# A change to a kernel

A Trainium2 kernel in raw Bass. Each change is traced through the code before it is run; then its result is given, and at the end why.

## The inputs

From the reference program:

~~~python
kernel_name = 'mk_gnn_ffn_d1_gnn_r32_0107b0'
~~~

The reference program's inputs, by name, type and shape:

~~~text
x: float32 [625, 256]
src: int32 [20000]
dst: int32 [20000]
L0_gnn_W0: float32 [512, 256]
L0_gnn_b0: float32 [256]
L0_gnn_W1: float32 [512, 256]
L0_gnn_b1: float32 [256]
L0_gnn_W2: float32 [512, 256]
L0_gnn_b2: float32 [256]
L0_gnn_Wf: float32 [1024, 256]
L0_gnn_bf: float32 [256]
L0_ffn_Wg: float32 [256, 8]
L0_ffn_bg: float32 [8]
L0_ffn_W1: float32 [8, 256, 512]
L0_ffn_b1: float32 [8, 512]
L0_ffn_W2: float32 [8, 512, 256]
L0_ffn_b2: float32 [8, 256]
~~~

## The kernel

This version passes the check below. Parts that the changes do not touch are left out, as marked.

~~~python
import concourse.bass as bass
from concourse import mybir
from contextlib import ExitStack
import numpy as np
NODES = 625
EDGES = 20000
D = 256
LEVELS = 3
EXPERTS = 8
HID = 512
EPS = 1e-5
P = 128
NT = -(-NODES // P)
# ... lines 14 to 19 stand in the diff
ET = EDGES // EP
EH = 2
EQ = ET // EH
assert EP * ET == EDGES and EQ * EH == ET and EQ <= P
CT = 4
UNITS = ET // CT
UNROLL = 8
# ... lines 27 to 30 left out
CHUNKS = UNROLL + 2 * (UNITS - UNROLL)
# ... lines 32 to 45 left out
AW = NPAD + WD
# ... lines 47 to 60 left out
def build(nc, x, src, dst, W, B, Wf, bf, Wg, bg, W1, b1, W2, b2, out):
# ... lines 62 to 65 left out
    AX = mybir.AxisListType
    ds = bass.ds
    ctx = ExitStack()
    with ctx:
        def sb(name, shape, dt, scope=ctx):
            return scope.enter_context(nc.sbuf_tensor(name, shape, dt))
        def sem(name):
            return ctx.enter_context(nc.semaphore(name))
# ... lines 74 to 77 left out
        x_sb = sb("x_sb", [P, NT, D], f32)
        x1_sb = sb("x1_sb", [P, NT, D], f32)
        ident = sb("ident", [P, P], f32)
        ones_sq = sb("ones_sq", [P, P], f32r)
# ... lines 82 to 85 left out
        std = sb("std", [P, NT], f32)
        rstd = sb("rstd", [P, NT], f32)
        var_eps = sb("var_eps", [P, NT], f32)
# ... lines 89 to 96 left out
        z0 = sb("z0", [P, KC, NPAD], f32, gnn)
# ... lines 98 to 103 left out
        w_stage = sb("w_stage", [P, 3, KC, D], f32, gnn)
        w_hi = sb("w_hi", [P, 2, KC, 3 * D], f32r, gnn)
        w_lo = sb("w_lo", [P, 2, KC, 3 * D], f32r, gnn)
        b_level = sb("b_level", [P, LEVELS - 1, D], f32, gnn)
        b0_col = sb("b0_col", [P, KC], f32, gnn)
        a_f = sb("a_f", [P, NT, AW], f32, gnn)
        a_hi = sb("a_hi", [P, NT, AW], f32r, gnn)
        cnt_f = sb("cnt_f", [P, NPAD], f32, gnn)
# ... lines 112 to 116 left out
        ys_hi = sb("ys_hi", [P, NT, D], f32r, gnn)
        ys_lo = sb("ys_lo", [P, NT, D], f32r, gnn)
        xn = x1_sb
        src_nat = sb("src_nat", [EQ, EH, EP], i32, gnn)
        dst_nat = sb("dst_nat", [EQ, EH, EP], i32, gnn)
# ... lines 122 to 124 left out
        edge_key = sb("edge_key", [EP, ET], f32, gnn)
        edge_rel = sb("edge_rel", [EP, 2, ET], i16, gnn)
        span = sb("span", [EQ, 2], f32, gnn)
        span_diag = sb("span_diag", [EQ, 2, EQ], f32, gnn)
# ... lines 129 to 196 left out
        bank = [ctx.enter_context(nc.psum_tensor(f"bank{i}", [P, 512], f32)) for i in range(2)]
        cnt_ps = ctx.enter_context(nc.psum_tensor("cnt_ps", [P, 1024], f32))
        bank += [cnt_ps[:, 0:512], cnt_ps[:, 512:1024]]
        bank += [ctx.enter_context(nc.psum_tensor("bank4", [P, 512], f32))]
        g_ps = [ctx.enter_context(nc.psum_tensor(f"g_ps{i}", [P, 512], f32)) for i in range(3)]
# ... lines 202 to 206 left out
        x_in = sem("x_in")
        small_in = sem("small_in")
        w_in = [sem(f"w_in{l}") for l in range(LEVELS + 1)]
# ... lines 210 to 215 left out
        w_split = sem("w_split")
# ... lines 217 to 224 left out
        span_ready = sem("span_ready")
        span_ps = sem("span_ps")
        span_read = sem("span_read")
        max_read = sem("max_read")
        edge_t_done = sem("edge_t_done")
        edge_col_done = sem("edge_col_done")
        edge_key_done = sem("edge_key_done")
        tables = sem("tables")
        base_ready = sem("base_ready")
# ... lines 234 to 239 stand in the diff
        gen_zeroed = sem("gen_zeroed")
        gen_base = sem("gen_base")
        gen_turn = sem("gen_turn")
# ... lines 243 to 250 left out
        var_ready = sem("var_ready")
        std_ready = sem("std_ready")
        rstd_ready = sem("rstd_ready")
        rstd_rough = sem("rstd_rough")
# ... lines 255 to 259 left out
        own0_ready = sem("own0_ready")
        own0_scaled = sem("own0_scaled")
        z0_ready = sem("z0_ready")
# ... lines 263 to 265 left out
        a_written = sem("a_written")
        meta_ready = sem("meta_ready")
        a_added = sem("a_added")
        cnt_done = sem("cnt_done")
        cnt_read = sem("cnt_read")
        rdeg_ready = sem("rdeg_ready")
        b0_in = sem("b0_in")
# ... lines 273 to 277 left out
        ys_ready = sem("ys_ready")
        z_done = sem("z_done")
# ... lines 280 to 309 left out
        x1_stored = sem("x1_stored")
# ... lines 311 to 313 left out
        HALVES = [(0, 3 * P), (3 * P, NPAD)]
        Z_OUT = [(h, c) for h in range(2) for c in range(KC)]
        def part(i):
            (h, c) = Z_OUT[i]
            return slice(HALVES[h][0], min(HALVES[h][1], USED)), c
        def xn_bank(i):
            (a, b) = HALVES[Z_OUT[i][0]]
            return (bank[2], bank[3], bank[4], g_ps[0])[i][:, 0:b - a]
# ... lines 322 to 327 stand in the diff
        def ys_bank(l, t):
            return bank[(4, 2, 3, 2, 3)[t] if l == 0 else (4, 2, 3)[t % 3]][:, 0:D]
        COLS = [slice(0, SPLIT), slice(SPLIT, NPAD)]
        def gather_ps(h):
            return (bank[0], g_ps[1])[h][:, 0:D].rearrange("p (k s) -> p k s", k=KC)
# ... lines 333 to 336 left out
        def experts_of(kind, a, b):
            _, ids = nc.values_load_multi_w_load_instructions(
# ... lines 339 to 370 left out
        def edge_cols(a):
            return bank[3 + a][0:EP, 0:ET].rearrange("p (j q) -> p q j", j=EH)
# ... lines 373 to 375 left out
        def _(sp):
            def load_weights(l):
                if l < LEVELS:
                    sp.dma_start(w_stage[:, 0:2, :, :],
                                 W[l].rearrange("(h k p) d -> p h k d", h=2, k=KC)).then_inc(w_in[l], 16)
                sp.dma_start(w_stage[:, 2, :, :],
                             Wf[l * D:(l + 1) * D, :].rearrange("(k p) d -> p k d", k=KC)).then_inc(w_in[l], 16)
            sp.dma_start(dst_nat[:], dst.rearrange("(q j e) -> q j e", j=EH, e=EP)).then_inc(dst_in, 16)
# ... lines 384 to 390 stand in the diff
            sp.dma_start(b0_col[:], B[0].rearrange("(k p) -> p k", k=KC), allow_slow_non_contiguous=True)\
                .then_inc(b0_in, 16)
            sp.dma_start(wg_sb[:], Wg.rearrange("(k p) e -> p k e", k=KC)).then_inc(ffn_w_in, 16)
            sp.dma_start(bg_bc[:], bg.partition_broadcast(P)).then_inc(ffn_w_in, 16)
            for e in range(EXPERTS):
# ... lines 396 to 402 stand in the diff
                    sp.wait_ge(ut_ready, 4)
                    sp.wait_ge(consts, 9)
                    for e in range(EXPERTS):
                        sp.dma_start(b1_bc[:, e, :], b1[e].partition_broadcast(P)).then_inc(b1_in, 16)
                    sp.dma_start(b2_bc[:], b2.rearrange("e d -> (e d)").partition_broadcast(P)
                                 .rearrange("p (e d) -> p e d", e=EXPERTS)).then_inc(b2_in, 16)
# ... lines 409 to 415 stand in the diff
            sp.dma_start(x2_rows[NPAD:, :], x2_f[:, 0, :]).then_inc(x2_stored, 16)
            sp.wait_ge(experts_ready, 2)
            more = pairs(sp)
            is_odd = odd_tile(sp)
            for h in range(2):
                sp.wait_ge(x_got[h], more * 16 + 16)
            sp.wait_ge(scattered, more * 32 + is_odd * 16 + FIXED * 16)
            sp.sem_inc(all_scattered, 1)
        @block.gpsimd
        def _(pool):
            n = [0]
            def chain(ins):
                n[0] += 1
                ins.then_inc(pool_chain, 1)
                pool.wait_ge(pool_chain, n[0])
            pool.memset(x_sb[:, NT - 1, :], 0.0).then_inc(x_zeroed, 1)
# ... lines 432 to 462 left out
            def split_weights(l):
                r = l % 2
                pool.wait_ge(w_in[l], 32 if l < LEVELS else 16)
                if l >= 2:
                    pool.wait_ge(z_done, 4 * (l - 1))
                    pool.wait_ge(g_added, l - 1)
                parts = [(2, w_stage[:, 2, :, :])]
                if l < LEVELS:
                    chain(pool.tensor_tensor(w_stage[:, 0, :, :], w_stage[:, 0, :, :], w_stage[:, 1, :, :], ALU.subtract))
                    parts = [(0, w_stage[:, 1, :, :]), (1, w_stage[:, 0, :, :]), (2, w_stage[:, 2, :, :])]
                for i, part in parts:
                    pool.tensor_copy(w_hi[:, r, :, i * D:(i + 1) * D], part).then_inc(pool_chain, 1)
                    n[0] += 1
                pool.wait_ge(pool_chain, n[0])
                for i, part in parts:
                    pool.tensor_tensor(w_lo[:, r, :, i * D:(i + 1) * D], part,
                                       w_hi[:, r, :, i * D:(i + 1) * D].bitcast(f32), ALU.subtract)\
                        .then_inc(pool_chain, 1)
                    n[0] += 1
                pool.wait_ge(pool_chain, n[0])
                pool.sem_inc(w_split, 1)
            pool.wait_ge(span_read, 2)
            pool.wait_ge(max_read, 2)
            pool.wait_ge(consts, 5)
            lo, hi = span_bc[0:1, 0, :], span_bc[0:1, 1, :]
            chain(pool.tensor_tensor(over[:], hi, limit[:], ALU.subtract))
            chain(pool.tensor_tensor(flags[:, 0:CHUNKS], over[:], lo, ALU.subtract))
            chain(pool.tensor_tensor(flags[:, CHUNKS:2 * CHUNKS - 2], hi[:, 0:CHUNKS - 2], lo[:, 2:], ALU.subtract))
            pool.tensor_scalar(flags[:, 2 * CHUNKS - 2:], lo[:, SPLIT_CHUNK:SPLIT_CHUNK + 2], -1.0,
                               float(SPLIT - 1), ALU.mult, ALU.add).then_inc(flagged, 1)
            pool.wait_ge(xn_ready, NT)
# ... lines 494 to 503 stand in the diff
            split_weights(3)
            pool.wait_ge(x1_ready, NT)
            small = dict(allow_small_or_imprecise_dtypes=True)
# ... lines 507 to 511 left out
            pool.affine_select(out=iota_e[:], in_=iota_e[:], compare_op=ALU.is_ge, fill=-1.0, base=NODES - 1,
# ... lines 513 to 526 left out
            def scatter(b, rows):
                pool.indirect_dma_start(
                    out=out, out_offset=bass.IndirectOffsetOnAxis(ap=rows, axis=0),
# ... lines 530 to 536 stand in the diff
                pool.wait_ge(y_ready, s + 1)
                scatter(s % 4, row_of[:, s:s + 1])
                if AHEAD + s < FIXED + 4:
# ... lines 540 to 564 left out
        def _(act):
# ... lines 566 to 569 left out
            def key_table(g):
                w = TURN_W[g]
                act.copy(turn_keys(g), count_key[:, :, 0:w].unsqueeze(3).broadcast_to((P, NT, w, CT)))\
                    .then_inc(tables, 1)
# ... lines 574 to 576 left out
            act.copy(edge_nat[:, 0, :, :], lo_nat[:]).then_inc(edge_nat_done, 1)
# ... lines 578 to 580 left out
            act.copy(edge_rel[:, 0, :].rearrange("p (q j) -> p q j", j=EH), edge_cols(0)).then_inc(edge_col_done, 1)
# ... lines 582 to 584 left out
            def chunk_starts(a):
                _, starts = nc.values_load_multi_w_load_instructions(
                    base_i[0:1, a:a + 8], engines=(mybir.EngineType.Activation,), min_val=0, max_val=NODES - 1,
                    skip_runtime_bounds_check_because="the least of a chunk's node numbers, which are below NODES")
                return starts
            def write_pair(g, a, starts):
                for k in (a, a + 1):
                    act.wait_ge(pane_done, k + 1)
                    if k >= 2:
                        act.wait_ge(a_written, k - 1)
                    act.copy((a_hi, a_f)[k % 2][:, :, ds(starts[k - a], TURN_W[g])],
                             pane(k).rearrange("p (n w) -> p n w", n=NT)).then_inc(a_written, 1)
            def write_chunks(g, a, b):
                for a in range(a, b, 8):
# ... lines 599 to 610 stand in the diff
            def w_upper(i):
                act.copy(w_hi[:, 0, :, i * D:(i + 1) * D], w_stage[:, (1, 0, 2)[i], :, :]).then_inc(w_hi_done, 1)
            def ht_upper(i):
                (h, c) = Z_OUT[i]
                act.wait_ge(xn_t_done, i + 1)
                a, b = HALVES[h]
                act.copy(ht_hi[:, c, a:b], xn_bank(i)).then_inc(ht_hi_done, 1)
            def own0_out(i):
                cols, c = part(i)
                act.wait_ge(own0_ps, i + 1)
                act.activation(z0[:, c, cols], own0_bank(i), ACT.Identity, bias=b0_col[:, c:c + 1])\
                    .then_inc(own0_ready, 1)
            def ys_upper(l, t):
                if l:
                    act.wait_ge(ys_f_ready, (l - 1) * NT + t + 1)
                    act.copy(ys_hi[:, t, :], ys_f[:, t, :]).then_inc(ys_hi_done, 1)
# ... lines 627 to 651 stand in the diff
                    write_pair(g, chunks_before(u) + 2 * j, starts[2 * j:2 * j + 2])
                return starts[4:]
# ... lines 654 to 677 stand in the diff
                    act.wait_ge(gen_written, turn * UNROLL + (c + 2))
                    act.wait_ge(gen_done, turn * UNROLL + (c + 1))
                    act.copy(a_f[:, :, ds(start, WD)], gen_pane(c)).then_inc(gen_written, 1)
            act.wait_ge(meta_ready, 1)
            with act.If(general(act) > 0):
                act.sem_inc(gen_written, 2)
                act.wait_ge(gen_ready, 1)
                with act.Fori(0, pass_count(act)) as v:
                    act.wait_ge(gen_base, v + 1)
                    act.sem_inc(pass_begun, 1)
# ... lines 688 to 693 stand in the diff
                    if l == 0:
                        act.wait_ge(z0_ready, i + 1)
                    else:
                        act.wait_ge(z_done, 4 * l + i + 1)
                    act.activation(ut_hi[:, c, cols], z0[:, c, cols] if l == 0 else z_bank(i), ACT.Relu)\
                        .then_inc(ut_hi_done, 1)
                if l < LEVELS - 1:
# ... lines 701 to 706 left out
            act.wait_ge(var_ready, 2)
            act.activation(std[:], var_eps[:], ACT.Sqrt).then_inc(std_ready, 1)
# ... lines 709 to 747 left out
        def _(dve):
# ... lines 749 to 754 left out
            def chain(ins):
                mark(ins)
                wait_marked()
# ... lines 758 to 769 left out
            def read_span(a, op, done):
                dve.tensor_reduce(span_bc[:, a, 0:UNROLL], span_cols(a)[:, 0:2 * UNROLL].rearrange("p (c h) -> p c h", h=2),
                                  AX.X, op).then_inc(done, 1)
                dve.tensor_copy(span_bc[:, a, UNROLL:], span_cols(a)[:, 2 * UNROLL:]).then_inc(done, 1)
# ... lines 774 to 780 left out
            dve.wait_ge(span_ps, 1)
# ... lines 782 to 788 left out
            def hot_pair(b):
                u, w = 2 * b, TURN_W[2 * b // UNROLL]
                if u >= RING:
                    dve.wait_ge(pane_done, chunks_before(u - RING + 2))
                rel = edge_rel[:, :, u * CT:(u + 2) * CT].rearrange("p a (c i) -> p a c i", i=CT)
                dve.tensor_tensor(hot_lo[:, u % RING:u % RING + 2, :, :],
                                  iota_lo[0:EP].unsqueeze(1).broadcast_to((EP, 2, P, CT)),
                                  rel[:, 0].unsqueeze(2).broadcast_to((EP, 2, P, CT)), ALU.is_equal)
                dve.tensor_tensor(hot_keys(u, 2),
                                  turn_keys(u // UNROLL)[0:EP].rearrange("p n w i -> p (n w) i").unsqueeze(1)
                                  .broadcast_to((EP, 2, NT * w, CT)),
                                  rel[:, 1].unsqueeze(2).broadcast_to((EP, 2, NT * w, CT)), ALU.is_equal)\
                    .then_inc(hot_made, 2)
            dve.wait_ge(tables, 2)
            dve.wait_ge(edge_col_done, 2)
# ... lines 804 to 815 stand in the diff
            for t in range(NT):
# ... lines 817 to 852 stand in the diff
            def ys_lower(l, t):
                dve.wait_ge(ys_hi_done, l * NT + t + 1)
                if l == 0:
                    dve.tensor_tensor(ys_lo[:, t, :], ys_bank(l, t), ys_hi[:, t, :].bitcast(f32),
                                      ALU.subtract).then_inc(ys_ready, 1)
                else:
                    dve.tensor_tensor(ys_lo[:, t, :], ys_f[:, t, :], ys_hi[:, t, :].bitcast(f32), ALU.subtract)\
                        .then_inc(ys_ready, 1)
            def ys_full(l, t):
                dve.wait_ge(ys_done, l * NT + t + 1)
                dve.scalar_tensor_tensor(ys_f[:, t, :], ys_bank(l, t), rdeg_col[:, t:t + 1], b_level[:, l - 1, :],
                                         ALU.mult, ALU.add).then_inc(ys_f_ready, 1)
            def add_halves(h, ready):
                dve.wait_ge(a_written, ready)
# ... lines 867 to 886 stand in the diff
                                  edge_key[:].rearrange("p (c i) -> p c i", i=CT),
                                  gen_span[0:EP, 0, :].unsqueeze(2).broadcast_to((EP, UNITS, CT)), ALU.subtract)
                dve.tensor_copy(gen_base_i, gen_span[0:1, 0, :]).then_inc(gen_base, 1)
# ... lines 890 to 904 left out
            with dve.If(general(dve) > 0):
# ... lines 906 to 911 left out
                dve.tensor_tensor(gen_width, gen_span[0:1, 1, :], gen_span[0:1, 0, :], ALU.subtract).then_inc(gen_step, 1)
                dve.wait_ge(gen_step, 5)
                dve.tensor_reduce(widest, gen_width, AX.X, ALU.max).then_inc(gen_step, 1)
# ... lines 915 to 917 left out
                dve.tensor_reduce(passes, needed, AX.X, ALU.add).then_inc(gen_step, 1)
                dve.wait_ge(gen_step, 8)
                dve.memset(a_f[:], 0.0).then_inc(gen_zeroed, 1)
# ... lines 921 to 923 left out
                dve.wait_ge(edge_key_done, 1)
                with dve.Fori(0, pass_count(dve)) as v:
# ... lines 926 to 931 left out
                        gen_hot_turn(v * TURNS + g, g)
                    dve.tensor_scalar(gen_span[:, 0, :], gen_span[:, 0, :], float(WD), float(NPAD),
# ... lines 934 to 950 stand in the diff
                dve.scalar_tensor_tensor(ut_lo[:, c, cols], z0[:, c, cols] if l == 0 else z_bank(i), 0.0,
# ... lines 952 to 969 stand in the diff
            dve.wait_ge(rdeg_ready, 1)
            dve.wait_ge(bf_added, 16)
            dve.wait_ge(small_in, 16 * (LEVELS - 1))
            dve.wait_ge(g_added, 1)
            for t in range(NT):
                dve.tensor_tensor(x1_sb[:, t, :], g_tile(t), x_sb[:, t, :], ALU.add).then_inc(x_added, 1)
            for l in range(1, LEVELS):
# ... lines 977 to 986 left out
            for t in range(NT):
                same_bank = [u for u in range(NT) if u // 2 == t // 2]
                dve.wait_ge(g_done, same_bank[-1] + 1)
                dve.scalar_tensor_tensor(x1_sb[:, t, :], g_tile(t), rdeg_col[:, t:t + 1], x1_sb[:, t, :],
                                         ALU.mult, ALU.add).then_inc(x1_ready, 1)
# ... lines 992 to 1133 left out
        def _(pe):
# ... lines 1135 to 1151 left out
            def ys_product(l, t):
                r, cols, o = l % 2, slice(t * P, (t + 1) * P), ys_bank(l, t)
                (hi, lo) = (ht_hi, ht_lo) if l == 0 else (ut_hi, ut_lo)
                for k in range(KC):
                    last = exact3(o, (hi[:, k, cols], lo[:, k, cols]),
                                  (w_hi[:, r, k, 0:D], w_lo[:, r, k, 0:D]), k == 0, k == KC - 1)
                last.then_inc(ys_done, 1)
            def own0_product(i):
                cols, c = part(i)
                m = slice(D + c * P, D + (c + 1) * P)
                for k in range(KC):
                    last = exact3(own0_bank(i), (w_hi[:, 0, k, m], w_lo[:, 0, k, m]),
                                  (ht_hi[:, k, cols], ht_lo[:, k, cols]), k == 0, k == KC - 1)
                last.then_inc(own0_ps, 1)
            def g_product(l, t, hi, lo, first=False):
                r, cols = l % 2, slice(t * P, (t + 1) * P)
# ... lines 1168 to 1172 left out
            def sum_unit(u):
                if u % 2 == 0:
                    pe.wait_ge(hot_made, u + 2)
                for k, i0, n_i in chunks_of(u):
                    if k >= PANES:
                        pe.wait_ge(a_written, k - PANES + 1)
                    for i in range(i0, i0 + n_i):
                        last = pe.matmul(pane(k), hot_lo[:, u % RING, :, i], hot_keys(u)[:, 0, :, i],
                                         start=i == i0, stop=i == i0 + n_i - 1, skip_group_check=True)
                    last.then_inc(pane_done, 1)
            def sum_turn(g):
                for u in range(g * UNROLL, (g + 1) * UNROLL):
                    sum_unit(u)
            for u in range(UNROLL // 2):
                sum_unit(u)
            pe.wait_ge(span_ready, 2)
            pe.matmul(span_cols(1), ones_sq[0:EQ, :].bitcast(f32), span_diag[:, 1, :], start=True, stop=True)\
                .then_inc(span_ps, 1)
# ... lines 1191 to 1203 stand in the diff
                    last = pe.transpose(xn_bank(i)[:, t * P - a:(t + 1) * P - a], xn[:, t, c * P:(c + 1) * P], ident[:])
                last.then_inc(xn_t_done, 1)
# ... lines 1206 to 1235 stand in the diff
                    pe.wait_ge(gen_written, turn * UNROLL + (c + 1))
                    if c % GRING == 0:
                        pe.wait_ge(gen_hot, turn * UNROLL + (c + GRING))
                    for i in range(CT):
                        last = pe.matmul(bank[c % 2][:, 0:NT * WD], hot_lo[:, c % GRING, :, i],
                                         gen_keys()[:, c % GRING, :, i], start=i == 0, stop=False, skip_group_check=True)
                    last.then_inc(gen_free, 1)
                    pe.wait_ge(gen_written, turn * UNROLL + (c + 2))
                    pe.matmul(gen_pane(c), ident[:], a_f[:, :, ds(start, WD)], start=False, stop=True,
                              skip_group_check=True).then_inc(gen_done, 1)
            pe.wait_ge(meta_ready, 1)
            is_general = general(pe)
            with pe.If(is_general > 0):
                pe.sem_inc(gen_free, GRING)
                pe.wait_ge(gen_ready, 1)
                with pe.Fori(0, pass_count(pe)) as v:
                    pe.wait_ge(gen_base, v + 1)
                    pe.sem_inc(pass_begun, 1)
# ... lines 1254 to 1282 stand in the diff
                    exact3(z_bank(i), (w_hi[:, l % 2, k, D + c * P:D + (c + 1) * P],
                                       w_lo[:, l % 2, k, D + c * P:D + (c + 1) * P]),
                           (ut_hi[:, k, cols], ut_lo[:, k, cols]), k == 0, False)
            def add_h(l):
                for t in range(NT):
                    step = g_product(l, t, ut_hi, ut_lo, l == 1)
# ... lines 1289 to 1298 stand in the diff
                    own_part(l, 1)
                    for t in range(NT):
                        if t == 1:
# ... lines 1302 to 1304 left out
                        ys_product(l, t)
                    pe.wait_ge(ys_f_ready, (l - 1) * NT + 3)
                    own_part(l, 3)
                    pe.wait_ge(x_added, NT)
                    add_h(l)
                    pe.wait_ge(ys_f_ready, l * NT)
# ... lines 1311 to 1331 stand in the diff
                g_product(LEVELS, t, ut_hi, ut_lo).then_inc(g_done, 1)
            pe.wait_ge(ffn_w_in, 16 * (2 + 2 * EXPERTS))
            for k in range(KC):
                last = pe.matmul(bank[2][:, 0:EXPERTS], ones_sq[:].bitcast(f32), wg_sb[:, k, :], start=k == 0,
                                 stop=k == KC - 1, skip_group_check=True)
# ... lines 1337 to 1342 left out
            def gate(t):
                pe.wait_ge(xc_t_ready, t + 1)
                o = bank[4][:, t * EXPERTS:(t + 1) * EXPERTS]
                for k in range(KC):
                    last = pe.matmul(o, xc_t[:, k, t * P:(t + 1) * P], wg_sb[:, k, :], start=k == 0, stop=k == KC - 1,
                                     skip_group_check=True)
# ... lines 1349 to 1363 left out
            pe.matmul(before, tri_bf[:], both_bf[:].rearrange("p t e -> p (t e)"), start=True, stop=False,
                      skip_group_check=True)
# ... lines 1366 to 1368 left out
            for t in range(NT):
                last = pe.matmul(total, ones_bf[:], both_bf[:, t, :], start=False, stop=t == NT - 1,
                                 skip_group_check=True)
# ... lines 1372 to 1461 left out
~~~

## The check

Each version is built for the chip and then run in the instruction-level simulator with its race detector on. The run must end, and the outputs must be finite and agree with the reference within bounds. A version can fail by a data race, a semaphore race, a deadlock, NaN or inf, wrong values, a read of memory that it has not written, or a refusal by the build. The simulator fills memory that was never written with NaN and refuses most reads of bytes that still belong to an earlier tile. The race detector takes semaphore waits and drains, with what follows from them, as order. Queue order serves between TensorE's matmuls and transposes, except in the row-tile case below; on another engine it does not order a compute instruction's write after an earlier compute instruction's read, whatever the distance. It also counts as data races, when nothing orders them, two engines on one PSUM bank and 32-partition quadrant, reads included; two matmuls from different row tiles of one tiling mode into one bank and quadrant; and two Pool instructions in which different Q7 cores both read or both write the same 16 partitions, the cores being counted from each operand's start partition. A wait on an engine's compute instruction covers its earlier compute instructions. Most reads of SBUF or PSUM bytes last written under another tensor's name are refused, padding included.

## Change 1, to the kernel above

~~~diff
--- before.py
+++ after.py
@@ -14,6 +14,7 @@
 NPAD = NT * P
 USED = NODES + NODES % 2
 LAST = NODES - (NT - 1) * P
+EVEN = LAST // 16 * 16
 KC = D // P
 HC = HID // P
 EP = 125
@@ -234,6 +235,8 @@
         a_zeroed = sem("a_zeroed")
         w_diffed = sem("w_diffed")
         w_hi_done = sem("w_hi_done")
+        w1_diffed = sem("w1_diffed")
+        w1_hi_done = sem("w1_hi_done")
         hot_made = sem("hot_made")
         pane_done = sem("pane_done")
         gen_ready = sem("gen_ready")
@@ -322,6 +325,12 @@
         def z_bank(i):
             cols, _ = part(i)
             return bank[i][:, 0:cols.stop - cols.start]
+        def z0_bank(i):
+            cols, _ = part(i)
+            return (bank[2], bank[3], bank[0], bank[1])[i][:, 0:cols.stop - cols.start]
+        def cnt_bank(h):
+            (a, b) = HALVES[h]
+            return g_ps[h][:, 0:b - a]
         def own0_bank(i):
             cols, _ = part(i)
             return (g_ps[0], bank[4])[i % 2][:, 0:cols.stop - cols.start]
@@ -384,7 +393,8 @@
             sp.dma_start(src_nat[:], src.rearrange("(q j e) -> q j e", j=EH, e=EP)).then_inc(src_in, 16)
             sp.wait_ge(x_zeroed, 1)
             sp.dma_start(x_sb[:, 0:NT - 1, :], x_rows).then_inc(x_in, 16)
-            sp.dma_start(x_sb[0:LAST, NT - 1, :], x[(NT - 1) * P:NODES, :]).then_inc(x_in, 16)
+            sp.dma_start(x_sb[0:EVEN, NT - 1, :], x[(NT - 1) * P:(NT - 1) * P + EVEN, :]).then_inc(x_in, 16)
+            sp.dma_start(x_sb[EVEN:LAST, NT - 1, :], x[(NT - 1) * P + EVEN:NODES, :]).then_inc(x_in, 16)
             load_weights(0)
             for l in range(1, LEVELS):
                 sp.dma_start(b_level[:, l - 1, :], B[l].partition_broadcast(P)).then_inc(small_in, 16)
@@ -396,7 +406,7 @@
                 sp.dma_start(w1_sb[:, e, :, :], W1[e].rearrange("(k p) h -> p k h", k=KC)).then_inc(ffn_w_in, 16)
                 sp.dma_start(w2_sb[:, e, :, :], W2[e].rearrange("(k p) d -> p k d", k=HC)).then_inc(ffn_w_in, 16)
             for l in range(1, LEVELS + 1):
-                sp.wait_ge(w_split, l)
+                sp.wait_ge(w_split, l + 1)
                 load_weights(l)
                 if l == 2:
                     sp.wait_ge(g_added, 1)
@@ -409,7 +419,8 @@
             sp.wait_ge(x1_ready, NT)
             sp.dma_start(out[0:(NT - 1) * P, :].rearrange("(t p) d -> p t d", p=P), x1_sb[:, 0:NT - 1, :])\
                 .then_inc(x1_stored, 16)
-            sp.dma_start(out[(NT - 1) * P:NODES, :], x1_sb[0:LAST, NT - 1, :]).then_inc(x1_stored, 16)
+            sp.dma_start(out[(NT - 1) * P:(NT - 1) * P + EVEN, :], x1_sb[0:EVEN, NT - 1, :]).then_inc(x1_stored, 16)
+            sp.dma_start(out[(NT - 1) * P + EVEN:NODES, :], x1_sb[EVEN:LAST, NT - 1, :]).then_inc(x1_stored, 16)
             sp.dma_start(out[SPARE:, :], x1_sb[:, 0, :]).then_inc(x1_stored, 16)
             sp.wait_ge(x2_f_done, NT)
             sp.dma_start(x2_rows[0:NPAD, :].rearrange("(t p) d -> p t d", p=P), x2_f[:]).then_inc(x2_stored, 16)
@@ -494,10 +505,19 @@
             pool.dma_start(x_sb[:], bf.unsqueeze(0).unsqueeze(0).broadcast_to((P, NT, D)), accum_op=ALU.add)\
                 .then_inc(bf_added, 16)
             pool.wait_ge(a_added, 2 * NT)
+            pool.wait_ge(w_in[1], 32)
+            pool.tensor_tensor(w_stage[:, 0, :, :], w_stage[:, 0, :, :], w_stage[:, 1, :, :], ALU.subtract)\
+                .then_inc(w1_diffed, 1)
+            for i, n_hi in ((0, 1), (1, 3), (2, 3)):
+                pool.wait_ge(w1_hi_done, n_hi)
+                if i == 1:
+                    pool.wait_ge(w1_diffed, 1)
+                last = pool.tensor_tensor(w_lo[:, 1, :, i * D:(i + 1) * D], w_stage[:, (1, 0, 2)[i], :, :],
+                                          w_hi[:, 1, :, i * D:(i + 1) * D].bitcast(f32), ALU.subtract)
+            last.then_inc(w_split, 1)
             pool.iota(iota_key.rearrange("p (n w) i -> p n w i", n=NT),
                       pattern=[[KEY, NT], [1, WD], [0, CT]], base=0, channel_multiplier=0,
                       allow_small_or_imprecise_dtypes=True).then_inc(consts, 1)
-            split_weights(1)
             split_weights(2)
             pool.iota(iota_pos[:], pattern=[[1, P], [0, 2 * NT]], base=0, channel_multiplier=0,
                       allow_small_or_imprecise_dtypes=True).then_inc(pos_ready, 1)
@@ -530,7 +550,7 @@
                     in_=y_sb[:, b, :], in_offset=None, compute_op=ALU.add).then_inc(scattered, 16)
             for s in range(2, AHEAD):
                 gather(s, row_of[:, s:s + 1])
-            pool.wait_ge(x1_stored, 48)
+            pool.wait_ge(x1_stored, 64)
             for s in range(FIXED):
                 if s:
                     pool.wait_ge(scattered, s * 16)
@@ -599,12 +619,6 @@
                     starts = chunk_starts(a)
                     for k in range(a, a + 8, 2):
                         write_pair(g, k, starts[k - a:k - a + 2])
-            write_chunks(0, 0, 8)
-            key_table(2)
-            act.wait_ge(edge_col_done, 3)
-            act.copy(edge_key[:].rearrange("p (q j) -> p q j", j=EH), edge_cols(1)).then_inc(edge_key_done, 1)
-            act.wait_ge(var_ready, 1)
-            act.activation(std[:], var_eps[:], ACT.Sqrt).then_inc(std_ready, 1)
             def xn_row(t):
                 act.activation(xn[:, t, :], x_sb[:, t, :], ACT.Identity, bias=shift[:, t:t + 1], scale=rstd[:, t:t + 1])\
                     .then_inc(xn_ready, 1)
@@ -627,25 +641,45 @@
                     return
                 act.wait_ge(ys_done, t + 1)
                 act.copy(ys_hi[:, t, :], ys_bank(l, t)).then_inc(ys_hi_done, 1)
-            write_chunks(1, 8, 16)
+            starts = chunk_starts(0)
+            write_pair(0, 0, starts[0:2])
+            write_pair(0, 2, starts[2:4])
+            act.wait_ge(var_ready, 1)
+            act.activation(std[:], var_eps[:], ACT.Sqrt).then_inc(std_ready, 1)
+            write_pair(0, 4, starts[4:6])
+            key_table(2)
+            write_pair(0, 6, starts[6:8])
+            act.wait_ge(edge_col_done, 3)
+            act.copy(edge_key[:].rearrange("p (q j) -> p q j", j=EH), edge_cols(1)).then_inc(edge_key_done, 1)
+            act.wait_ge(w_in[0], 32)
+            w_upper(0)
+            starts = chunk_starts(8)
+            for j in range(4):
+                write_pair(1, 8 + 2 * j, starts[2 * j:2 * j + 2])
+            starts = chunk_starts(16)
+            write_pair(1, 16, starts[0:2])
             act.wait_ge(rstd_ready, 1)
-            xn_row(0)
-            starts = chunk_starts(16)
-            for j in range(4):
-                write_pair(1, 16 + 2 * j, starts[2 * j:2 * j + 2])
-                xn_row(1 + j)
+            for t in range(NT):
+                xn_row(t)
+                if t == 1:
+                    write_pair(1, 18, starts[2:4])
+                if t == 3:
+                    write_pair(1, 20, starts[4:6])
             key_table(3)
             act.wait_ge(w_diffed, 1)
+            w_upper(1)
+            write_pair(1, 22, starts[6:8])
             starts = chunk_starts(24)
-            for j in range(4):
-                write_pair(2, 24 + 2 * j, starts[2 * j:2 * j + 2])
-                if j < 3:
-                    w_upper(j)
+            write_pair(2, 24, starts[0:2])
+            ht_upper(0)
+            write_pair(2, 26, starts[2:4])
+            ht_upper(1)
+            w_upper(2)
+            write_pair(2, 28, starts[4:6])
+            ht_upper(2)
+            write_pair(2, 30, starts[6:8])
+            ht_upper(3)
             key_table(4)
-            starts = chunk_starts(32)
-            for j in range(4):
-                write_pair(2, 32 + 2 * j, starts[2 * j:2 * j + 2])
-                ht_upper(j)
             def write_units(g, u):
                 starts = chunk_starts(chunks_before(u))
                 for j in range(2):
@@ -654,24 +688,31 @@
             def write_rest(g, u, starts):
                 for j in range(2):
                     write_pair(g, chunks_before(u) + 2 * j, starts[2 * j:2 * j + 2])
+            rest = write_units(2, 20)
+            ys_upper(0, 0)
+            write_rest(2, 22, rest)
+            ys_upper(0, 1)
+            act.wait_ge(b0_in, 16)
             rest = write_units(3, 24)
+            ys_upper(0, 2)
             write_rest(3, 26, rest)
-            ys_upper(0, 0)
+            own0_out(0)
             rest = write_units(3, 28)
-            act.wait_ge(b0_in, 16)
-            ys_upper(0, 1)
-            own0_out(0)
+            ys_upper(0, 3)
             write_rest(3, 30, rest)
-            ys_upper(0, 2)
+            own0_out(1)
             rest = write_units(4, 32)
-            own0_out(1)
-            ys_upper(0, 3)
+            ys_upper(0, 4)
             write_rest(4, 34, rest)
             own0_out(2)
             rest = write_units(4, 36)
-            ys_upper(0, 4)
+            own0_out(3)
             write_rest(4, 38, rest)
-            own0_out(3)
+            def w1_upper(i):
+                act.copy(w_hi[:, 1, :, i * D:(i + 1) * D], w_stage[:, (1, 0, 2)[i], :, :]).then_inc(w1_hi_done, 1)
+            act.wait_ge(w_in[1], 32)
+            w1_upper(0)
+            w1_upper(2)
             def gen_write_turn(turn, g):
                 for c in range(UNROLL):
                     start = gen_start(act, g * UNROLL + c)
@@ -688,6 +729,13 @@
                     with act.Fori(0, TURNS) as g:
                         gen_write_turn(v * TURNS + g, g)
                 act.drain().then_inc(gen_complete, 1)
+            act.wait_ge(cnt_done, 1)
+            for h in (1, 0):
+                if h == 0:
+                    act.wait_ge(own0_scaled, 2)
+                act.copy(cnt_f[:, slice(*HALVES[h])], cnt_bank(h)).then_inc(cnt_read, 1)
+            act.wait_ge(w1_diffed, 1)
+            w1_upper(1)
             for l in range(LEVELS):
                 for i in range(4):
                     cols, c = part(i)
@@ -804,12 +852,7 @@
             hot_pair(0)
             relative_keys(UNROLL * CT, UNROLL, CHUNKS)
             hot_pair(1)
-            chain(dve.tensor_reduce(span[:, 1:2], dst_nat[:], AX.XY, ALU.max))
-            dve.tensor_scalar(span_diag[:, 1, :], ident[0:EQ, 0:EQ], span[:, 1:2], None, ALU.mult)\
-                .then_inc(span_ready, 1)
-            hot_pair(2)
-            hot_pair(3)
-            dve.wait_ge(x_in, 32)
+            dve.wait_ge(x_in, 48)
             for t in range(NT):
                 last = dve.bn_stats(stats[:, t, :], x_sb[:, t, :])
             chain(last)
@@ -817,36 +860,47 @@
                 last = dve.bn_aggr(mv[:, t, :], stats[:, t, :])
             chain(last)
             dve.tensor_scalar(var_eps[:], mv[:, :, 1], EPS, None, ALU.add).then_inc(var_ready, 1)
+            chain(dve.tensor_reduce(span[:, 1:2], dst_nat[:], AX.XY, ALU.max))
+            dve.tensor_scalar(span_diag[:, 1, :], ident[0:EQ, 0:EQ], span[:, 1:2], None, ALU.mult)\
+                .then_inc(span_ready, 1)
+            hot_pair(2)
+            dve.wait_ge(std_ready, 1)
+            dve.reciprocal(rstd[:], std[:]).then_inc(rstd_rough, 1)
+            hot_pair(3)
+            dve.wait_ge(span_ps, 2)
+            read_span(1, ALU.max, max_read)
             dve.wait_ge(tables, 3)
             dve.wait_ge(edge_col_done, 3)
             hot_pair(4)
-            dve.wait_ge(std_ready, 1)
-            dve.reciprocal(rstd[:], std[:]).then_inc(rstd_rough, 1)
-            dve.wait_ge(span_ps, 2)
-            read_span(1, ALU.max, max_read)
-            hot_pair(5)
-            hot_pair(6)
             dve.wait_ge(w_in[0], 32)
             dve.tensor_tensor(w_stage[:, 0, :, :], w_stage[:, 0, :, :], w_stage[:, 1, :, :], ALU.subtract)\
                 .then_inc(w_diffed, 1)
-            hot_pair(7)
-            dve.wait_ge(tables, 4)
-            hot_pair(8)
-            hot_pair(9)
-            hot_pair(10)
-            for i in range(3):
+            hot_pair(5)
+            hot_pair(6)
+            def w_lower(i):
                 dve.wait_ge(w_hi_done, i + 1)
-                last = dve.tensor_tensor(w_lo[:, 0, :, i * D:(i + 1) * D], w_stage[:, (1, 0, 2)[i], :, :],
+                return dve.tensor_tensor(w_lo[:, 0, :, i * D:(i + 1) * D], w_stage[:, (1, 0, 2)[i], :, :],
                                          w_hi[:, 0, :, i * D:(i + 1) * D].bitcast(f32), ALU.subtract)
-            last.then_inc(w_split, 1)
-            hot_pair(11)
-            dve.wait_ge(tables, 5)
-            hot_pair(12)
-            for i in range(4):
+            def ht_lower(i):
                 (a, b), c = HALVES[Z_OUT[i][0]], Z_OUT[i][1]
                 dve.wait_ge(ht_hi_done, i + 1)
                 dve.tensor_tensor(ht_lo[:, c, a:b], xn_bank(i), ht_hi[:, c, a:b].bitcast(f32),
                                   ALU.subtract).then_inc(ht_ready, 1)
+            hot_pair(7)
+            dve.wait_ge(tables, 4)
+            w_lower(0)
+            hot_pair(8)
+            hot_pair(9)
+            w_lower(1).then_inc(w_split, 1)
+            ht_lower(0)
+            ht_lower(1)
+            hot_pair(10)
+            ht_lower(2)
+            ht_lower(3)
+            hot_pair(11)
+            dve.wait_ge(tables, 5)
+            hot_pair(12)
+            w_lower(2).then_inc(w_split, 1)
             dve.wait_ge(flagged, 1)
             chain(dve.tensor_reduce(meta[:], flags[:], AX.X, ALU.max))
             dve.tensor_scalar(meta_i[:], meta[:], 0.0, None, ALU.is_ge).then_inc(meta_ready, 1)
@@ -867,20 +921,20 @@
                 for u in range(NT):
                     dve.tensor_tensor(a_hi[:, u, COLS[h]], a_hi[:, u, COLS[h]].bitcast(f32), a_f[:, u, COLS[h]],
                                       ALU.add).then_inc(a_added, 1)
+            ys_lower(0, 0)
             hot_pair(13)
+            ys_lower(0, 1)
             hot_pair(14)
+            ys_lower(0, 2)
             hot_pair(15)
-            ys_lower(0, 0)
             dve.wait_ge(tables, 6)
             hot_pair(16)
-            ys_lower(0, 1)
+            ys_lower(0, 3)
             hot_pair(17)
-            ys_lower(0, 2)
             add_halves(0, SPLIT_CHUNK)
             hot_pair(18)
-            ys_lower(0, 3)
+            ys_lower(0, 4)
             hot_pair(19)
-            ys_lower(0, 4)
             add_halves(1, CHUNKS)
             def gen_windows():
                 dve.tensor_tensor(edge_rel[:, 1, :].rearrange("p (c i) -> p c i", i=CT),
@@ -934,17 +988,18 @@
                                       ALU.add, ALU.min).then_inc(gen_moved, 1)
                     dve.wait_ge(gen_moved, v + 1)
             dve.wait_ge(cnt_done, 1)
-            dve.tensor_copy(cnt_f[:], cnt_ps[:, 0:NPAD]).then_inc(cnt_read, 1)
-            dve.wait_ge(cnt_read, 1)
             def scale_own0(i):
                 cols, c = part(i)
                 dve.wait_ge(own0_ready, i + 1)
-                dve.tensor_tensor(z0[:, c, cols], z0[:, c, cols], cnt_f[:, cols], ALU.mult).then_inc(own0_scaled, 1)
+                if i == 2:
+                    dve.wait_ge(cnt_read, 1)
+                dve.tensor_tensor(z0[:, c, cols], z0[:, c, cols],
+                                  cnt_bank(Z_OUT[i][0])[:, 0:cols.stop - cols.start], ALU.mult).then_inc(own0_scaled, 1)
             def add_gathered(i):
                 cols, c = part(i)
                 dve.wait_ge(own0_scaled, i + 1)
                 dve.wait_ge(z_done, i + 1)
-                dve.tensor_tensor(z0[:, c, cols], z0[:, c, cols], z_bank(i), ALU.add).then_inc(z0_ready, 1)
+                dve.tensor_tensor(z0[:, c, cols], z0[:, c, cols], z0_bank(i), ALU.add).then_inc(z0_ready, 1)
             def ut_lower(l, i):
                 cols, c = part(i)
                 dve.wait_ge(ut_hi_done, 4 * l + i + 1)
@@ -952,18 +1007,17 @@
                                          ut_hi[:, c, cols].bitcast(f32), ALU.max, ALU.subtract).then_inc(ut_ready, 1)
             for i in range(4):
                 scale_own0(i)
-            add_gathered(0)
+            for i in range(4):
+                add_gathered(i)
+            ut_lower(0, 0)
+            ut_lower(0, 1)
+            dve.wait_ge(cnt_read, 2)
             mark(dve.tensor_tensor(diag[:], cnt_f[:].rearrange("p (t m) -> p t m", t=NT),
                                    ident[:].unsqueeze(1).broadcast_to((P, NT, P)), ALU.mult))
-            add_gathered(1)
-            ut_lower(0, 0)
-            ut_lower(0, 1)
-            add_gathered(2)
+            ut_lower(0, 2)
+            ut_lower(0, 3)
             wait_marked()
             mark(dve.tensor_reduce(deg_col[:], diag[:], AX.X, ALU.add))
-            add_gathered(3)
-            ut_lower(0, 2)
-            ut_lower(0, 3)
             wait_marked()
             chain(dve.tensor_scalar(deg_col[:], deg_col[:], 1.0, None, ALU.max))
             dve.reciprocal(rdeg_col[:], deg_col[:]).then_inc(rdeg_ready, 1)
@@ -1191,13 +1245,12 @@
             for u in range(UNROLL // 2, UNROLL):
                 sum_unit(u)
             sum_turn(1)
-            for u in range(16, 20):
-                sum_unit(u)
             pe.wait_ge(span_read, 2)
             pe.wait_ge(max_read, 2)
             pe.wait_ge(edge_col_done, 3)
             pe.wait_ge(edge_key_done, 1)
-            for i, (h, c) in enumerate(Z_OUT):
+            def xn_transposes(i):
+                h, c = Z_OUT[i]
                 a, b = HALVES[h]
                 for t in range(a // P, b // P):
                     pe.wait_ge(xn_ready, t + 1)
@@ -1206,30 +1259,58 @@
             def sum_pair(u):
                 sum_unit(u)
                 sum_unit(u + 1)
-            for u in range(20, 28, 2):
-                sum_pair(u)
+            sum_pair(16)
+            xn_transposes(0)
+            xn_transposes(1)
+            sum_pair(18)
+            xn_transposes(2)
+            xn_transposes(3)
+            sum_pair(20)
             pe.wait_ge(w_split, 1)
             pe.wait_ge(ht_ready, 4)
             ys_product(0, 0)
+            sum_pair(22)
+            ys_product(0, 1)
+            sum_pair(24)
+            ys_product(0, 2)
+            sum_pair(26)
+            own0_product(0)
             sum_pair(28)
-            ys_product(0, 1)
-            own0_product(0)
-            sum_pair(30)
-            ys_product(0, 2)
-            sum_pair(32)
-            pe.wait_ge(ys_ready, 1)
-            own0_product(1)
             pe.wait_ge(ys_ready, 2)
             ys_product(0, 3)
+            sum_pair(30)
+            own0_product(1)
+            sum_pair(32)
+            pe.wait_ge(ys_ready, 3)
+            ys_product(0, 4)
             sum_pair(34)
             pe.wait_ge(own0_ready, 1)
             own0_product(2)
             sum_pair(36)
-            pe.wait_ge(ys_ready, 3)
-            ys_product(0, 4)
-            sum_pair(38)
             pe.wait_ge(own0_ready, 2)
             own0_product(3)
+            def degrees(h, ones, a_t):
+                cols = slice(*HALVES[h])
+                for u in range(NT):
+                    pe.wait_ge(a_added, h * NT + u + 1)
+                    yield pe.matmul(cnt_bank(h), ones, a_t[:, u, cols], start=u == 0, stop=u == NT - 1,
+                                    skip_group_check=True)
+            def gathered_sum(o, i, y_parts, a_t, first):
+                cols, c = part(i)
+                m = slice(c * P, (c + 1) * P)
+                for u in range(NT):
+                    for y in y_parts:
+                        step = pe.matmul(o, y[:, u, m], a_t[:, u, cols],
+                                         start=first and u == 0 and y is y_parts[0],
+                                         stop=u == NT - 1 and y is y_parts[-1], skip_group_check=True)
+                return step
+            pe.wait_ge(own0_ready, 3)
+            for _ in degrees(0, ones_sq[:], a_hi):
+                pass
+            pe.wait_ge(ys_ready, NT)
+            gathered_sum(z0_bank(0), 0, [ys_hi, ys_lo], a_hi, True)
+            sum_pair(38)
+            gathered_sum(z0_bank(1), 1, [ys_hi, ys_lo], a_hi, True)
             def gen_sum_turn(turn, g):
                 for c in range(UNROLL):
                     start = gen_start(pe, g * UNROLL + c)
@@ -1254,29 +1335,17 @@
                     with pe.Fori(0, TURNS) as g:
                         gen_sum_turn(v * TURNS + g, g)
                 pe.wait_ge(gen_complete, 1)
-            pe.wait_ge(ys_ready, NT)
-            parts = [slice(0, 512), slice(512, NPAD)]
-            def degrees(ones, a_t):
-                for u in range(NT):
-                    pe.wait_ge(a_added, NT + u + 1)
-                    for cols in parts:
-                        last = pe.matmul(cnt_ps[:, cols], ones, a_t[:, u, cols], start=u == 0, stop=u == NT - 1,
-                                         skip_group_check=True)
+            pe.wait_ge(a_written, CHUNKS)
+            with pe.If(is_general > 0):
+                for h in range(2):
+                    for last in degrees(h, ones_sq[:].bitcast(f32), a_f):
+                        pass
                 last.then_inc(cnt_done, 1)
-            with pe.If(is_general > 0):
-                degrees(ones_sq[:].bitcast(f32), a_f)
             with pe.Else():
-                degrees(ones_sq[:], a_hi)
-            pe.wait_ge(a_written, CHUNKS)
-            def gathered_sum(i, y_parts, a_t, first):
-                cols, c = part(i)
-                m = slice(c * P, (c + 1) * P)
-                for u in range(NT):
-                    for y in y_parts:
-                        step = pe.matmul(z_bank(i), y[:, u, m], a_t[:, u, cols],
-                                         start=first and u == 0 and y is y_parts[0],
-                                         stop=u == NT - 1 and y is y_parts[-1], skip_group_check=True)
-                step.then_inc(z_done, 1)
+                for u, last in enumerate(degrees(1, ones_sq[:], a_hi)):
+                    if u == 0:
+                        last.then_inc(z_done, 2)
+                last.then_inc(cnt_done, 1)
             def own_part(l, i):
                 cols, c = part(i)
                 for k in range(KC):
@@ -1289,10 +1358,8 @@
                 step.then_inc(g_added, 1)
             def level_sums(l, y_parts, a_t):
                 if l == 0:
-                    for i in range(4):
-                        if i == 2:
-                            pe.wait_ge(cnt_read, 1)
-                        gathered_sum(i, y_parts, a_t, True)
+                    for i in range(0 if a_t is a_f else 2, 4):
+                        gathered_sum(z0_bank(i), i, y_parts, a_t, True).then_inc(z_done, 1)
                 else:
                     pe.wait_ge(ut_ready, 4 * (l - 1) + 2)
                     own_part(l, 0)
@@ -1311,21 +1378,23 @@
                     own_part(l, 2)
                     pe.wait_ge(ys_ready, (l + 1) * NT)
                     for i in range(4):
-                        gathered_sum(i, y_parts, a_t, False)
+                        gathered_sum(z_bank(i), i, y_parts, a_t, False).then_inc(z_done, 1)
             for l in range(LEVELS):
                 if l:
-                    pe.wait_ge(w_split, l + 1)
+                    pe.wait_ge(w_split, l + 2)
                 with pe.If(is_general > 0):
                     level_sums(l, [ys_hi[:].bitcast(f32), ys_lo[:].bitcast(f32)], a_f)
                 with pe.Else():
                     level_sums(l, [ys_hi, ys_lo], a_hi)
                 if l == 0:
+                    pe.wait_ge(w_split, 2)
                     pe.wait_ge(u_zeroed, 2)
-                    pe.wait_ge(own0_ready, 4)
+                    pe.wait_ge(cnt_read, 2)
+                    pe.wait_ge(own0_scaled, 4)
                     for t in range(NT):
                         last = g_product(0, t, ht_hi, ht_lo, True)
                     last.then_inc(g_added, 1)
-            pe.wait_ge(w_split, LEVELS + 1)
+            pe.wait_ge(w_split, LEVELS + 2)
             for t in range(NT):
                 if t in (0, 3):
                     pe.wait_ge(ut_ready, 4 * LEVELS - (0 if t else 2))
~~~

### Trace

1. Hunks in order.
- `EVEN = 113 // 16 * 16 = 112`; new semaphores `w1_diffed`, `w1_hi_done`.
- `z0_bank` = banks 2, 3, 0, 1; `cnt_bank(h)` = `g_ps[h]`.
- Last tile of `x_sb` and of `out` moved by two DMAs each; `x_in` waits 48, `x1_stored` 64.
- `w_split` thresholds raised by one.
- Level 1 weight split shared by Pool and ACT; `iota_key` now follows it.
- ACT writes, `xn` rows, key tables, `w_upper`, `ht_upper`, `ys_upper`, `own0_out` reordered; ACT copies `cnt_f`.
- DVE order changed to match; `scale_own0` reads PSUM counts.
- PE: transposes and products reordered, half 0 of degrees and two gathered sums moved early, `z_done` counted differently.

2. Split DMAs. Rows 0–111 and row 112 of the last tile cover 113 rows. `x_in` gets three increments of 16, and DVE waits for 48. Output gets four increments, and Pool waits for 64. The Trainium skill's DMA page says only the full count means all data landed; both waits are full totals.

3. `w_split`. `w_lower(1).then_inc` gives 1, `w_lower(2)` 2, Pool's block 3, `split_weights(2)` 4, `split_weights(3)` 5. SP waits 2, 3, 4 for loads 1, 2, 3; PE waits 1 for parts 0 and 1, 2 for part 2, then 3, 4, and `LEVELS + 2` = 5. Do DVE and Pool increments race? Pool's third follows `w_in[1]`, which SP starts only after 2. They are ordered.

4. Level 1 split. Pool differences stage 0 after `w_in[1]` 32. ACT copies stage 1 and stage 2 (`w1_hi_done` 1, 2), then waits `w1_diffed` and copies stage 0 (3). Pool's part 0 needs 1; parts 1 and 2 need 3. Pool's own read of its new stage 0 has `pool.wait_ge(w1_diffed, 1)`. Load 2 overwrites `w_stage` after `w_split` 3, which follows all three ACT reads. Closed.

5. Does `iota_key`, now behind `w1_hi_done` 3, block anything? ACT gives that 3 after its general section, so if the general branch waits on that constant there would be a cycle there. The printed lines do not show that wait, and the branch is taken only when the span flags fail. On the ordinary branch SP's wait for 9 constants comes after loading level 2, so it does not hold up Pool.

6. Key tables. `key_table(2)` now runs after pane 5, while `hot_pair(3)` may still read turn 0's table. Would it overwrite it? The `turn_keys` definition is left out. The old order put `key_table(4)` after chunk 31 while pairs 10 and 11 of turn 2 still lay ahead, so two alternating slots would already have raced there. With three or more slots, table 2 does not land on table 0. `key_table(3)` comes after pane 21, unit 14, which needs `hot_made` 16: even turn 1's table is finished by then.

7. Early deadlock trace. PE units 0–3 use pairs 0 and 1. ACT writes chunks 0–3, takes `var_ready`, gives `std_ready`. DVE has already raised `span_ready` and made pair 2 before waiting for it. Chunks 6 and 7 need pair 3, which follows. `max_read` precedes pair 4, and PE wants it only after unit 15. No cycle.

8. Could DVE's `read_span(1)` now meet ACT's copy from `edge_cols(1)` in bank 4? Formerly `std_ready` ordered them. `span_cols` is left out; banks 2 and `g_ps[0]` are free at that time, and no printed line places it in bank 4. It stays a residual risk.

9. Middle trace. `w_lower(1)` needs ACT after chunk 21, which needs pair 7; it stands after pair 9. `ht_lower(0)` and `(1)` need transposes after unit 17 and chunks to 27: pair 8. `ht_lower(2)` and `(3)` need units 18–19: pair 9. `ys_lower(0,0)` needs units 20–21 (pair 10). `add_halves(0)` after pair 17 can see up to chunk 63, as `chunks_before(36)` = 64; ACT reaches there through `own0_out(1)` and `ys_upper(0,4)`, both fed earlier on PE. All progress.

10. Bank reuse. ys tile 3 in bank 2 waits `ys_ready` 2, which also frees bank 4 for `own0_product(1)`. Tile 4 in bank 3 waits 3. `own0_product(2)` and `(3)` wait `own0_ready` 1 and 2. Degrees half 0 in `g_ps[0]` waits `own0_ready` 3. `z0_bank(0)` and `(1)` wait `ys_ready` 5. Banks 0, 1 and `g_ps[1]` wait `a_written` CHUNKS.

11. Early half 0 reads `a_hi` columns 0–383 after five `a_added`. Are they final? `add_halves(0)` covers `0:SPLIT`, and the flag requires later chunks to start at SPLIT or above. SPLIT's value is left out. If it is at least 384, columns are final and untouched by later ACT writes. The printed schedule places the split late (after pair 17 of 20), which agrees with a large SPLIT.

12. Counts. The `z_done` 2 rides on the first matmul of half 1; the Trainium skill's TensorE page says matmuls complete in program order, so both earlier sums are covered. Sums 2 and 3 make 4, matching `split_weights(2)`; the general branch adds four singly.

13. Collision between ACT and DVE on counts. DVE scales 0 and 1 from `g_ps[0]` while ACT copies `g_ps[1]`. DVE's scale 2 waits `cnt_read` 1; ACT's half 0 waits `own0_scaled` 2. Each bank changes hands under a wait. Scale 2 reads 626 − 384 = 242 columns of 256 written. Each DVE instruction has a single PSUM input, as the PSUM page demands. `diag` waits `cnt_read` 2 for all 640 columns.

14. Later reuse. `g_product(0)` waits `cnt_read` 2 and `own0_scaled` 4 before overwriting `g_ps`. Level 1's `own_part(1, 0)` writes bank 0, which held `z0_bank(2)`; it waits `ut_ready` 2, and DVE runs all four `add_gathered` before the first `ut_lower`. Closed.

15. Forecast. Every printed exchange closes. The riskiest new access is PE's early read of half 0 of `a_hi`, closed by `pe.wait_ge(a_added, h * NT + u + 1)` provided SPLIT covers 384 columns. Remaining doubt is in the left-out bank and table definitions. A pass is expected.

Verdict before the run: it passes the check (chance of passing: 72 in 100).

### Result

The version passed the check. It also gave the right result on a Trainium2 chip.

## Why change 1 passed

A near version failed with a data race:

~~~text
PsumBankConflict: PSUM bank conflict (core 0): DVE READ(g_ps0) and the earlier Activation READ(g_ps0) both use PSUM bank 5, partitions 0-31, and nothing orders them: the earlier instruction is Activation instruction #108 and engine DVE is only synchronized with Activation instructions through #105.
Prior Instruction I-1410 : ACT TensorCopy wait:S[cnt_done]>=1 out=[dt.float32@cnt_f_set:[[640, 128], [1, 384]]] in=[dt.float32@g_ps0_set:[[512, 128], [1, 384]]]  update:S[cnt_read]++1
[cut]
~~~

From that version to this one:

~~~diff
--- before.py
+++ after.py
@@ -731,6 +731,8 @@
                 act.drain().then_inc(gen_complete, 1)
             act.wait_ge(cnt_done, 1)
-            for h, (a, b) in enumerate(HALVES):
-                act.copy(cnt_f[:, a:b], cnt_bank(h)).then_inc(cnt_read, 1)
+            for h in (1, 0):
+                if h == 0:
+                    act.wait_ge(own0_scaled, 2)
+                act.copy(cnt_f[:, slice(*HALVES[h])], cnt_bank(h)).then_inc(cnt_read, 1)
             act.wait_ge(w1_diffed, 1)
             w1_upper(1)
@@ -990,4 +992,6 @@
                 cols, c = part(i)
                 dve.wait_ge(own0_ready, i + 1)
+                if i == 2:
+                    dve.wait_ge(cnt_read, 1)
                 dve.tensor_tensor(z0[:, c, cols], z0[:, c, cols],
                                   cnt_bank(Z_OUT[i][0])[:, 0:cols.stop - cols.start], ALU.mult).then_inc(own0_scaled, 1)
~~~

The place most likely to break is the count data. The change puts it in `g_ps[0]` and `g_ps[1]`, and two engines read it there: ACT copies it to `cnt_f`, and DVE multiplies by it in `scale_own0`. Both reads become ready at `cnt_done` 1. The PSUM page says two engines on one bank and quadrant collide, reads against reads included.

Here the two engines take opposite halves. ACT copies `g_ps[1]` first while DVE scales parts 0 and 1 from `g_ps[0]`. They then swap under two waits: `act.wait_ge(own0_scaled, 2)` before ACT copies half 0, and `dve.wait_ge(cnt_read, 1)` at `i == 2` before DVE reads half 1. Each wait is met by work that precedes the other, so there is no cycle.

The near version lacks both waits, and its ACT copies half 0 first. Its message names ACT's copy of `g_ps0` columns 0 to 383 into `cnt_f` and a DVE read of `g_ps0`, with DVE synchronized with ACT only through #105 and the copy being #108. The DVE instruction is not printed; it is likely the multiply of `scale_own0(0)` or `scale_own0(1)`. The run shows what the ACT-side wait and order prevent; leaving out the DVE-side wait alone is not run.

The trace in hindsight. The forecast was right. Step 13 decided it: "Each bank changes hands under a wait", with 626 − 384 = 242 of 256 columns. Step 8 rested on the left-out `span_cols`, step 6 on the left-out `turn_keys`, step 11 on the left-out SPLIT, inferred from where `add_halves(0)` stands, and step 5 on unprinted waits in the general branch. The pass settles steps 6, 8 and 11 for this run's inputs as far as the check sees; the general branch is not shown to have run. Step 15 put the greatest risk on the early read of `a_hi`, while the near failure lay in the hand-over of step 13.

To carry over. When a change lets two engines read the same PSUM result in place, check reads against reads per bank and quadrant, and follow the wait on each side of every hand-over.
